# A change to a kernel

A Trainium2 kernel in Tile. Each change is traced through the code before it is run; then its result is given, and at the end why.

## The kernel

This version passes the check below. Parts that the changes do not touch are left out, as marked.

~~~python
from contextlib import ExitStack
import concourse.bass as bass
import concourse.tile as tile
from concourse import mybir
from concourse._compat import with_exitstack
from concourse.masks import make_identity
F32 = mybir.dt.float32
F16 = mybir.dt.float16
BF16 = mybir.dt.bfloat16
I32 = mybir.dt.int32
U16 = mybir.dt.uint16
AF = mybir.ActivationFunctionType
# ... lines 13 to 44 left out
):
    nc = tc.nc
    P = 128
    N, D = x.shape
    H = a_src1.shape[0]
    E = src.shape[0]
    NT = N // P
    DC = D // P
    HALF = D // 2
    EC = E // P
    EH = EC // 2
    HK = DC // 2
    HN = N // 2
    SQ = 32
    L, R = slice(0, HALF), slice(HALF, D)
    assert N == NT * P and NT == 4 and D == DC * P and E == EC * P and EC == 2 * EH and EH <= P
    assert N <= 512 and HALF <= 512 and DC == 2 * HK
    const = ctx.enter_context(tc.tile_pool(name="const", bufs=1))
    keep = ctx.enter_context(tc.tile_pool(name="keep", bufs=1))
    wpool = ctx.enter_context(tc.tile_pool(name="weights", bufs=1))
    hpool = ctx.enter_context(tc.tile_pool(name="hpool", bufs=2))
    small = ctx.enter_context(tc.tile_pool(name="small", bufs=4))
    qpool = ctx.enter_context(tc.tile_pool(name="qpool", bufs=4))
    drows = ctx.enter_context(tc.tile_pool(name="drows", bufs=2, space=bass.MemoryType.DRAM))
# ... lines 69 to 72 left out
    bc = ctx.enter_context(tc.tile_pool(name="bc", bufs=1, space=bass.MemoryType.PSUM))
    mm = counting.enter_context(tc.tile_pool(name="mm0", bufs=3, space=bass.MemoryType.PSUM))
    held = counting.enter_context(tc.tile_pool(name="held", bufs=2, space=bass.MemoryType.PSUM))
    def row_bcast(ap_row):
        return bass.AP(tensor=ap_row.tensor, offset=ap_row.offset, ap=[[0, P], [1, D]])
    idx_i = ohp.tile([EH, 2, 2, P], I32, name="idx_i")
    for j, v in enumerate((dst, src)):
        nc.sync.dma_start(idx_i[:, j], v.rearrange("(r c p) -> c r p", p=P, c=EH))
    def load_x():
        t_ = hpool.tile([P, NT, D], F32, name="hs")
        for t in range(NT):
            nc.sync.dma_start(t_[:, t, :], x[t * P:(t + 1) * P, :])
# ... lines 85 to 95 stand in the diff
        def rest():
            nc.gpsimd.dma_start(W[h][0][:, :, R], m[HK * P:, R].rearrange("(k p) d -> p k d", p=P),
                                accum_op=ALU.add)
        return rest
    TH = 2 * P
    def third(rows_, k, n):
        return rows_[:, 2 * k:2 * k + 2, n * TH:(n + 1) * TH]
    def square(t_, j):
        return t_[:, j * 2 * TH:(j + 1) * 2 * TH].rearrange("p (k n) -> p k n", k=2)
    CHUNKS = {"w1": ((0, 3), (2, 5), (1, 4)), "w2": ((0, 1), (2, 3), (4, 5))}
    def add_up(o, i):
        nc.gpsimd.dma_start(o, i, accum_op=ALU.add)
    def thirds_of(m, slot, flat, rows_):
        chunks = CHUNKS[slot]
        def part(k, n):
            lo, hi = chunks[k]
            return m[lo * P:(hi + 1) * P, n * TH:(n + 1) * TH].rearrange("(k p) d -> p k d", p=P)[:, ::hi - lo]
        def load_rows(k):
            for j, c in enumerate(chunks[k]):
                nc.sync.dma_start(rows_[:, 2 * k + j, :], m[c * P:(c + 1) * P, :])
        def load_pairs():
            pair_ = flat(1)
            for j, (p, k0, k1, n) in enumerate((("P13", 0, 2, 2), ("P12", 0, 1, 0))):
                B_[p] = square(pair_, j)
                nc.sync.dma_start(B_[p], part(k0, n))
                add_up(B_[p], part(k1, n))
        def load_four(*names):
            four = flat(4)
            for j, p in enumerate(("P11", "P10")):
                B_[p] = square(four, j)
                if p in names:
                    nc.sync.dma_start(B_[p], part(0, 1))
            add_up(B_["P11"], part(1, 1))
        raw = {(k, n): third(rows_, k, n) for k in range(3) for n in range(3)}
        B_ = dict(P8=raw[0, 2], P9=raw[0, 0], P5=raw[0, 1], P14=raw[2, 1], P4=raw[2, 0], P0=raw[1, 2], P3=raw[2, 2],
                  P7=raw[1, 0], P1=raw[1, 1])
# ... lines 132 to 137 left out
        ops = dict(P2=op("P2", "P12", "P13", ALU.subtract), P6=op("P6", "P14", "P4", ALU.subtract),
                   P4=op("P4", "P13", "P4", ALU.add), P10=op("P10", "P5", "P1", ALU.add), P0=op("P0", "P12", "P0", ALU.add),
                   P1=op("P1", "P6", "P1", ALU.add), P3=op("P3", "P10", "P3", ALU.subtract), P7=op("P7", "P6", "P7", ALU.add))
        return B_, part, load_rows, load_pairs, load_four, ops
    def load_thirds(h):
        tiles = {}
# ... lines 144 to 147 left out
        rows_ = wpool.tile([P, DC, D], F32, name="w2r")
        B_, part, load_rows, load_pairs, load_four, ops = thirds_of(w1[:, h * D:(h + 1) * D], "w2", flat, rows_)
# ... lines 150 to 156 left out
    def load_second(h):
        B_, part, load_rows, load_pairs, load_four, ops = thirds_of(w2[h * D:(h + 1) * D, :], "w1", w1_sums.get, w1_rows)
        def load_rest():
            load_rows(1)
            add_up(B_["P1"], part(1, 2))
            load_rows(2)
            add_up(B_["P14"], part(0, 1))
            add_up(B_["P0"], B_["P12"])
            load_four("P11", "P10")
            add_up(B_["P10"], B_["P1"])
        ops["P7"] = lambda: add_up(B_["P7"], B_["P6"])
        return B_, ops, load_pairs, lambda: load_rows(0), load_rest
    def load_w1(h, slot="w2"):
        return load_w(W1, h, slot, w1[:, h * D:(h + 1) * D])
    def load_w2(h, slot):
        return load_w(W2, h, slot, w2[h * D:(h + 1) * D, :])
    def load_a(h, a_s, a_d):
        A[h] = []
        for name, a in (("a_s", a_s), ("a_d", a_d)):
            v = wpool.tile([P, D], F32, name=name)
            nc.sync.dma_start(v, row_bcast(a))
            A[h].append(v)
    x_sb = hpool.tile([P, NT, D], F32, name="hs")
    w1_rows = wpool.tile([P, DC, D], F32, name="w1r")
    w1_halves = {j: wpool.tile([P, HK, HALF], F32, name=f"w1t{j}") for j in (1, 2, 4)}
# ... lines 182 to 201 left out
    def sums_by_dma(W_, m, slot):
        lo_, hi_, t1_ = W_
        t2, t4 = (w1_halves[j] if slot == "w1" else wpool.tile([P, HK, HALF], F32, name=f"{slot}t{j}") for j in (2, 4))
# ... lines 205 to 208 left out
        return dict(P1=lo_[:, :, L], P2=hi_[:, :, L], P3=hi_[:, :, R], P4=t4, P5=t1_, P6=t2,
                    P7=lo_[:, :, R]), additions
# ... lines 211 to 216 left out
        for _ in range(n):
# ... lines 218 to 297 left out
    absent = keep.tile([P, NT, N], BF16, name="absent")
# ... lines 299 to 304 left out
    def left(aT, s):
        a11, a12 = aT[:, :HK, :HN], aT[:, HK:, :HN]
        a21, a22 = aT[:, :HK, HN:], aT[:, HK:, HN:]
        tt = nc.vector.tensor_tensor
        return dict(P1=a11, P2=a12, P3=s[:, 2], P4=a22, P5=s[:, 0], P6=s[:, 1], P7=a21), [
            lambda: tt(s[:, 0], a21, a22, op=ALU.subtract),
            lambda: tt(s[:, 1], s[:, 0], a11, op=ALU.subtract),
            lambda: tt(a21, a11, a21, op=ALU.subtract),
            lambda: tt(s[:, 2], a12, s[:, 1], op=ALU.add),
        ]
    def right(W_, slot):
        lo, hi, t1 = W_
        b11, t3, b21, b22 = lo[:, :, L], lo[:, :, R], hi[:, :, L], hi[:, :, R]
        t2, t4 = (w1_halves[j] if slot == "w1" else wpool.tile([P, HK, HALF], F32, name=f"{slot}t{j}") for j in (2, 4))
        tt = nc.vector.tensor_tensor
        return dict(P1=b11, P2=b21, P3=b22, P4=t4, P5=t1, P6=t2, P7=t3), [
            lambda: tt(t2, t1, b22, op=ALU.add),
            lambda: tt(t4, t2, b21, op=ALU.add),
        ]
    def product(ps, A_, B_, p, i, start, between=None):
        for k in range(HK):
            if between and k == HK - 1:
                between()
            nc.tensor.matmul(ps[:, :HALF], A_[p][:, k, i * P:(i + 1) * P], B_[p][:, k, :],
                             start=start and k == 0, stop=k == HK - 1, skip_group_check=True)
    HS, AL, BC = {}, {}, {}
    def new_alpha(h):
        AL[h] = (wide[:, h % 2, :NT], small.tile([P, NT], F32, name="al_d"))
    def half_logits(h, t):
        return [lambda al=al, a=a, sign=sign: nc.vector.scalar_tensor_tensor(
            scr, HS[h][:, t, :], sign, a, op0=ALU.mult, op1=ALU.mult, accum_out=al[:, t:t + 1])
            for al, a, sign in zip(AL[h], A[h], (1.0, -1.0))]
    def logits(h, feats, t):
        for al, a, sign in zip(AL[h], A[h], (1.0, -1.0)):
# ... lines 339 to 346 stand in the diff
            def multiply():
                if start:
                    bank[i] = mm.tile([P, 512], F32, name="mm")
                product(bank[i], XA, B_, p, i, start)
            return multiply, lambda: empty(i, bank[i][:, :HALF])
        steps = [
            ("P1", True, lambda i, ps: nc.scalar.copy(hs[:, 2 + i, L], ps)),
            ("P2", False, lambda i, ps: nc.scalar.copy(hs[:, i, L], ps)),
            ("P6", True, lambda i, ps: tt(hs[:, i, R], hs[:, 2 + i, L], ps, op=ALU.add)),
            ("P7", True, lambda i, ps: tt(hs[:, 2 + i, R], hs[:, i, R], ps, op=ALU.add)),
            ("P4", False, lambda i, ps: tt(hs[:, 2 + i, L], hs[:, i, R], ps, op=ALU.add)),
            ("P5", True, lambda i, ps: tt(hs[:, 2 + i, R], ps, hs[:, 2 + i, R], op=ALU.subtract)),
            ("P3", False, lambda i, ps: tt(hs[:, i, R], ps, hs[:, i, R], op=ALU.subtract)),
        ]
        return [pair(p, i, start, empty) for p, start, empty in steps for i in range(2)]
    STEPS = dict(P8=("a", (1, 2), 1.0), P13=("x", (1, 2), -1.0), P9=("b", (1, 0), 1.0), P2=("y", (0, 0), 1.0),
                 P4=("x", (1, 0), 1.0), P12=("y", (1, 0), -1.0), P6=("x", (1, 1), 1.0), P0=("y", (1, 2), 1.0),
# ... lines 364 to 370 stand in the diff
            chain, o, sign = STEPS[p]
            copied = fresh and o not in begun
            begun.add(o)
            def multiply(between=None):
                first = chain not in bank
                if first:
                    bank[chain] = mm.tile([P, 512], F32, name="mm")
                for i in range(2):
                    for k in range(2):
                        if between and i == k == 1:
                            between()
                        nc.tensor.matmul(bank[chain][:, i * TH:(i + 1) * TH], A_[p][:, k, i * P:(i + 1) * P], B_[p][:, k, :],
                                         start=first and i == k == 0, stop=k == 1, skip_group_check=True)
            def empty():
                ps = bank[chain].rearrange("p (i n) -> p i n", i=2)
# ... lines 386 to 393 stand in the diff
                    nc.vector.tensor_tensor(out(o), out(o), ps, op=ALU.add if sign > 0 else ALU.subtract)
            return multiply, empty
        return [step(p) for p in order]
    def project_by_thirds(h, A_, B_):
        HS[h] = hpool.tile([P, NT, D], F32, name="hs")
        new_alpha(h)
# ... lines 400 to 407 stand in the diff
            def multiply(between=None):
                if start:
                    bank[i] = mm.tile([P, 512], F32, name="mm")
                product(bank[i], A_, B_, p, i, start, between)
            def empty():
                a, ps = acc(i), bank[i][:, :HALF]
                if new:
                    nc.vector.tensor_scalar(a, ps, 1.0, None, op0=ALU.mult)
                else:
                    nc.vector.tensor_tensor(a, a, ps, op=ALU.subtract if p == "P7" else ALU.add)
            return multiply, empty
        steps = [
            ("P1", True, lambda i: u2[:, i, :], True),
            ("P2", False, lambda i: h2[:, i, L], False),
            ("P6", True, lambda i: u2[:, i, :], False),
            ("P7", True, lambda i: h2[:, 2 + i, R], False),
            ("P4", False, lambda i: h2[:, 2 + i, L], False),
            ("P5", True, lambda i: h2[:, 2 + i, R], False),
            ("P3", False, lambda i: h2[:, i, R], False),
        ]
        return [pair(p, i, *rest) for p, *rest in steps for i in range(2)]
    def weight_sums():
# ... lines 430 to 434 left out
        B_, additions1 = sums_by_dma(W1[1], w1[:, D:2 * D], "w2")
# ... lines 436 to 438 left out
    b1T = const.tile([P, H * DC], F32, name="b1T")
    nb1T = const.tile([P, H * DC], F32, name="nb1T")
    def counted(t, ps):
        nc.scalar.copy(cnt[:, t, :], ps[:, :N])
        nc.scalar.activation(absent[:, t, :], ps[:, :N], AF.Relu, bias=far, scale=NO_EDGE)
# ... lines 444 to 449 left out
    def first_projection(h, XA, B_, between):
        HS[h] = hs = hpool.tile([P, NT, D], F32, name="hs")
        new_alpha(h)
        bank = {}
        def step(p, over, i, out, op):
            def multiply():
                if over is None:
                    bank[p, i] = (held if p == "P1" else mm).tile([P, 512], F32, name="held" if p == "P1" else "mm")
                else:
                    bank[p, i] = bank[over, i]
                product(bank[p, i], XA, B_, p, i, over is None)
            def empty():
                ps, o = bank[p, i][:, :HALF], out(i)
                if op is None:
                    nc.scalar.copy(o, ps)
                else:
                    nc.vector.tensor_tensor(o, o, ps, op=op)
# ... lines 467 to 476 left out
        def firsts():
            for k in range(HK):
                if k == HK - 1:
                    between()
                for i in range(2):
                    if k == 0:
                        bank["P1", i] = held.tile([P, 512], F32, name="held")
                    nc.tensor.matmul(bank["P1", i][:, :HALF], XA["P1"][:, k, i * P:(i + 1) * P], B_["P1"][:, k, :],
                                     start=k == 0, stop=k == HK - 1, skip_group_check=True)
        items = [step(p, over, i, out, op) for p, over, out, op in steps for i in range(2)]
        for i, multiply in enumerate((firsts, lambda: None)):
# ... lines 488 to 494 left out
    def row_out(h):
        turned = small.tile([P, SQ], F32, name="turned", bufs=1)
        nc.vector.transpose(turned, wide[:, h % 2, :])
        row = drows.tile([NT, P], F32, name="drow")
        for j in range(P // SQ):
            nc.sync.dma_start(row[:, j * SQ:(j + 1) * SQ], turned[j * SQ:j * SQ + NT, :])
        BC[h] = qpool.tile([P, N], F32, name="q")
        r = row[:, :]
        nc.sync.dma_start(BC[h], bass.AP(tensor=r.tensor, offset=r.offset, ap=[[0, P], [1, N]]))
    def lift(h, t):
        q = BC[h] if 0 < h < H and t + 1 == NT else qpool.tile([P, N], F32, name="q")
        nc.scalar.activation(q, BC[h][:, :N], AF.Identity, bias=AL[h][1][:, t:t + 1], scale=-1.0)
        return q
    def leak(q):
        nc.vector.scalar_tensor_tensor(q, q, NEG_SLOPE, q, op0=ALU.mult, op1=ALU.min)
    def rank(q, t):
        nmax = small.tile([P, 1], F32, name="nmax")
        nc.vector.tensor_tensor_reduce(out=q, in0=q, in1=(cnt if folded else absent)[:, t, :], scale=1.0,
                                       scalar=-NO_EDGE / 2 if folded else -NO_EDGE, op0=ALU.add, op1=ALU.min, accum_out=nmax)
        if folded:
            dens[t] = small.tile([P, 1], F32, name="den")
            nc.scalar.activation(q, q, AF.Exp, bias=nmax, scale=-1.0, accum_out=dens[t])
        else:
            nc.scalar.activation(q, q, AF.Exp, bias=nmax, scale=-1.0)
        return q
# ... lines 520 to 523 left out
    def fold_count(t):
        nc.vector.tensor_tensor(cnt[:, t, :], absent[:, t, :], cnt[:, t, :], op=ALU.subtract)
# ... lines 526 to 530 left out
    XA, xsums = left(xT, xS)
# ... lines 532 to 537 left out
    if not general:
# ... lines 539 to 569 left out
        def sources(chunks, between):
# ... lines 571 to 611 left out
        pos, made, quarter, waiting = 0, set(), EC // NT, []
        for n, batch in enumerate(batches):
# ... lines 614 to 616 left out
            sources(kinds(batch, False), waiting)
# ... lines 618 to 623 left out
            while n < len(wants) and pos < wants[n]:
                if pos == wholes:
                    pairs = projection(1, XA, B1)
                    items += [(m, e, False) for m, e in pairs[:4]]
                multiply, empty, on_vector = items[pos]
                multiply()
                if on_vector:
                    waiting.append(empty)
# ... lines 632 to 659 left out
    else:
# ... lines 661 to 676 left out
        for m, e, _ in items:
# ... lines 678 to 681 left out
        pairs = projection(1, XA, B1)
# ... lines 683 to 692 left out
    mm = ctx.enter_context(tc.tile_pool(name="mm", bufs=5, space=bass.MemoryType.PSUM))
    late = ctx.enter_context(tc.tile_pool(name="late", bufs=1))
    h2 = late.tile([P, NT, D], F32, name="h2")
    pass_ = late.tile([P, 2, 2 * TH], F32, name="pass")
    veiled = absent.rearrange("p t n -> p (t n)").bitcast(F32).rearrange("p (j n) -> p j n", j=2)
    passed = [t_[:, j] for t_ in (pass_, veiled) for j in range(2)]
    u2 = pass_.rearrange("p j n -> p (j n)")[:, :2 * HALF].rearrange("p (i n) -> p i n", i=2)
    gT = late.tile([P, DC, N], F32, name="gT")
    gS = late.tile([P, 3, HK, HN], F32, name="gS")
# ... lines 702 to 704 left out
    def weigh(q, t, scale=True):
        if folded:
            den = dens.pop(t)
        else:
            den = small.tile([P, 1], F32, name="den")
            nc.vector.scalar_tensor_tensor(q, q, 1.0, cnt[:, t, :], op0=ALU.mult, op1=ALU.mult,
                                           accum_out=den)
        rden = small.tile([P, 1], F32, name="rden")
        nc.vector.tensor_scalar(rden, den, EPS_DEN, None, op0=ALU.add)
        nc.vector.reciprocal(rden, rden)
        if scale:
            nc.vector.tensor_scalar(q, q, rden, None, op0=ALU.mult)
        return rden
    def turn(q, t):
        ps = tr.tile([P, 512], F32, name="tr")
        for s in range(NT):
            nc.tensor.transpose(ps[:, s * P:(s + 1) * P], q[:, s * P:(s + 1) * P], ident)
        nc.scalar.copy(PT[:, :, t * P:(t + 1) * P], ps[:, :N].rearrange("p (s d) -> p s d", d=P))
    parted = {}
    def turn_out(q, t, rden=None):
        if rden is not None:
            nc.scalar.activation(q, q, AF.Copy, scale=rden)
        apart = pS[:, t].rearrange("p k n -> p (k n)") if t < 3 else work.tile([P, N], F32, name="nr")
        apart = apart.bitcast(U16)
        nc.scalar.copy(apart.rearrange("p (h n) -> p h n", h=2), q.bitcast(U16).rearrange("p (n h) -> p h n", h=2))
        parted[t] = work.tile([P, N], F32, name="zr", bufs=3).bitcast(U16)
        nc.sync.dma_start(parted[t].rearrange("p (j d) -> p j d", d=P), apart, transpose=True)
    def turn_in(t):
        nc.scalar.copy(PT.rearrange("p s n -> p (s n)").bitcast(U16).rearrange("p (s n h) -> p s n h", s=NT, h=2)[
            :, :, t * P:(t + 1) * P, :], parted.pop(t).rearrange("p (h s d) -> p s d h", h=2, s=NT))
    def elu(h, c, z, cols, name, spare=None):
        j = h * DC + c
# ... lines 737 to 739 left out
        nc.scalar.activation(neg, z, AF.Relu, bias=nb1T[:, j:j + 1], scale=-1.0)
        nc.scalar.activation(pos, z, AF.Relu, bias=b1T[:, j:j + 1])
        nc.scalar.activation(neg, neg, AF.Exp, scale=-1.0)
        return lambda: nc.vector.scalar_tensor_tensor(gT[:, c, cols], neg, -1.0, pos, op0=ALU.add, op1=ALU.add)
    def aggregate(h, c):
        ps = mm.tile([P, 512], F32, name="mm")
        for s in range(NT):
            nc.tensor.matmul(ps[:, :N], HS[h][:, s, c * P:(c + 1) * P], PT[:, s, :],
# ... lines 748 to 750 left out
    def left_sums(h):
        hs = HS[h]
        a11, a12, a21, a22 = hs[:, :2, L], hs[:, 2:, L], hs[:, :2, R], hs[:, 2:, R]
        s1, s2, s4 = (gS.rearrange("p a k n -> p a (k n)")[:, j, :].rearrange("p (k n) -> p k n", k=2)
                      for j in range(3))
        tt = nc.vector.tensor_tensor
        return dict(P1=a11, P2=a12, P3=s4, P4=a22, P5=s1, P6=s2, P7=a21), [
            lambda: tt(s1, a21, a22, op=ALU.subtract),
            lambda: tt(s2, s1, a11, op=ALU.subtract),
            lambda: tt(a21, a11, a21, op=ALU.subtract),
            lambda: tt(s4, a12, s2, op=ALU.add),
        ]
    def right_sums():
        b11, b12, b21, b22 = PT[:, :2, near], PT[:, :2, far_], PT[:, 2:, near], PT[:, 2:, far_]
        t1, t2, t4 = pS[:, 0], pS[:, 1], pS[:, 2]
        tt = nc.vector.tensor_tensor
        return dict(P1=b11, P2=b21, P3=b22, P4=t4, P5=t1, P6=t2, P7=b12), [
            lambda: tt(t1, b11, b12, op=ALU.add),
            lambda: tt(t2, t1, b22, op=ALU.add),
# ... lines 770 to 782 stand in the diff
            zr = work.tile([P, N], F32, name="zr", bufs=3)
            bank = {}
            def part(p, over=None):
                if over is None:
                    bank[p] = mm.tile([P, 512], F32, name="mm")
                else:
                    bank[p] = bank[over]
                for k in range(2):
                    nc.tensor.matmul(bank[p][:, :HN], A_[p][:, k, c * P:(c + 1) * P], B_[p][:, k, :],
                                     start=over is None and k == 0, stop=k == 1, skip_group_check=True)
                return bank[p][:, :HN]
            nc.scalar.copy(u, part("P1"))
            if h == c == 0:
                logarithm(slice(1, NT))
            if behind:
                behind = behind[0]()
            tt(u, u, part("P6"), op=ALU.add)
            tt(w, u, part("P7"), op=ALU.add)
# ... lines 801 to 816 stand in the diff
        return behind[0]()
    load_a(1, a_src1[1], a_dst1[1])
    gF, xF = gT.rearrange("p c n -> p (c n)"), xS.rearrange("p a k n -> p (a k n)")
    RELOAD = 5
    stored = xdram.tile([P, RELOAD * 2 * TH], F32, name="xd")
    def x_thirds():
        a = {(i, k): xT[:, 2 * k:2 * k + 2, i * TH:(i + 1) * TH] for i in range(2) for k in range(3)}
        X = dict(P2=a[0, 0], P4=a[1, 2], P0=a[1, 1], P8=a[0, 2], P13=a[0, 1], P9=a[1, 0])
        X.update({p: square(gF, j) for j, p in enumerate(("P7", "P1", "P3", "P14", "P11"))})
        X.update({p: square(xF[:, lo:], 0) for lo, p in ((0, "P10"), (D, "P6"), (D + 2 * TH, "P12"), (D + 4 * TH, "P5"))})
        def op(o, u, v, how):
# ... lines 828 to 831 left out
        early = [op(X["P7"], a[0, 0], a[0, 1], minus), op(X["P1"], X["P7"], a[0, 2], minus),
                 op(X["P6"], a[1, 2], X["P1"], minus), op(X["P3"], a[0, 2], a[0, 0], minus), negative(X["P14"], a[0, 2], a[1, 2]),
                 op(xT[:, :HK, HN:], xT[:, :HK, :HN], xT[:, :HK, HN:], minus), op(X["P11"], a[0, 1], a[1, 1], plus)]
        store = lambda: nc.sync.dma_start(stored, gF[:, :RELOAD * 2 * TH])
        late_ = dict(P10=op(X["P10"], X["P1"], a[1, 1], minus), P8=op(X["P8"], a[1, 0], a[1, 2], minus), P13=negative(X["P13"], a[0, 0], a[1, 2]),
                     P9=op(X["P9"], a[1, 0], a[1, 1], minus), P12=negative(X["P12"], a[0, 0], a[1, 1]),
                     P5=op(X["P5"], X["P10"], X["P8"], plus))
        return X, early, store, late_
    def reload_x():
        nc.sync.dma_start(gF[:, :RELOAD * 2 * TH], stored)
    AA, lsums = left_sums(0)
    BB, rsums = right_sums()
    some_logits = half_logits(1, 2)
    def give(t):
        weigh(q[t], t)
        turn_out(q[t], t)
    done = {n: (lambda n=n: pairs[n][1]()) for n in range(4, 13)}
    beside = {4: [lambda: give(0)], 5: [done[4]], 6: [done[5]], 7: [done[6], lambda: give(1)],
              8: [done[7], lambda: leak(q[3]), lambda: rank(q[3], 3), lambda: turn_in(0)], 9: [lambda: give(2), done[8]],
              10: [lambda: give(3), lambda: turn_in(1), done[9]], 11: [done[10], lsums[0]],
              12: [done[11], lambda: turn_in(2), *lsums[1:3]], 13: [done[12], lambda: turn_in(3), lambda: logarithm(slice(0, 1)), *rsums[:2]]}
    for n in range(4, 14):
        pairs[n][0]()
# ... lines 855 to 864 stand in the diff
    besides = [lsums[3], *some_logits]
# ... lines 866 to 872 stand in the diff
            for j, p in enumerate(names)})
        def op(o, u, v, how):
            return lambda: nc.vector.tensor_tensor(G[o], u, v, op=how)
        def negative(o, u, v):
            return lambda: nc.vector.scalar_tensor_tensor(G[o], u, -1.0, v, op0=ALU.mult, op1=ALU.subtract)
        plus, minus = ALU.add, ALU.subtract
        return G, dict(P8=op("P8", a[1, 0], a[1, 2], minus), P13=negative("P13", a[0, 0], a[1, 2]),
                       P14=negative("P14", a[0, 2], a[1, 2]), P3=op("P3", a[0, 2], a[0, 0], minus),
                       P12=negative("P12", a[0, 0], a[1, 1]), P9=op("P9", a[1, 0], a[1, 1], minus),
                       P7=op("P7", a[0, 0], a[0, 1], minus), P1=op("P1", G["P7"], a[0, 2], minus),
                       P6=op("P6", a[1, 2], G["P1"], minus), P10=op("P10", G["P1"], a[1, 1], minus),
                       P5=op("P5", G["P9"], G["P6"], minus), P11=op("P11", a[0, 1], a[1, 1], plus))
    def attended(k):
        b1_, b2_ = (wpool.tile([P, HK, HALF], F32, name=f"w2t{j}").rearrange("p k n -> p (k n)") for j in (2, 4))
        nc.sync.dma_start(b1_[:, :D], w2[(H - 1) * D + k * P:(H - 1) * D + (k + 1) * P, :])
        nc.sync.dma_start(b2_[:, :D], row_bcast(a_src2[0]))
        for b, cols in ((b2_, L), (b1_, R)):
            nc.sync.dma_start(b[:, D:], row_bcast(a_dst2[0])[:, cols])
        def times(cols, a, sign, out):
            return lambda: nc.vector.scalar_tensor_tensor(
# ... lines 893 to 902 stand in the diff
            A[H] = []
            for j, a in ((2, a_src2[0]), (4, a_dst2[0])):
                v = wpool.tile([P, HK, HALF], F32, name=f"w2t{j}").rearrange("p k n -> p (k n)")[:, :D]
# ... lines 906 to 986 stand in the diff
            AA, sums3 = left_sums(h + 1)
            for n in range(15):
                pairs[n][0]()
                for p in {0: ("P6", "P2"), 1: ("P4",), 4: ("P10",), 5: ("P0",), 6: ("P1",), 9: ("P7",),
                          12: ("P3",)}.get(n, ()):
                    sums[p]()
                if n == 5:
                    BB, rsums_ = right_sums()
                    sums3 += rsums_
                if n in (2, 3, 5, 6, 8, 9, 10):
                    for _ in range(2 if n == 8 else 1):
                        sums3.pop(0)()
                if n in (11, 13):
                    logits(h + 2, HS[h + 2], 2 + (n - 11) // 2)
                if n in in_third:
                    in_third.pop(n)()
                if n in (12, 14):
                    sums2.pop("P2" if n == 12 else "P6")()
# ... lines 1005 to 1011 stand in the diff
            pairs = projection(h + 2, XA, B_)
            for n in range(14):
                pairs[n][0]()
                if n == 0:
                    for f in attend:
                        f()
                if n in (1, 3):
                    sums[n // 2]()
                if n == 1:
                    AA, sums3 = left_sums(h + 1)
                pairs[n][1]()
                if n in (1, 2, 4):
                    turn_in((n + 2) // 2)
                if n == 5:
                    BB, sums3 = right_sums()
                if 1 <= n < 9:
                    sums3.pop(0)()
                if n == 0:
                    XB, early, store, late_ = x_thirds()
                if n in (2, 3, 5, 6, 7, 8, 9):
                    early.pop(0)()
                if n == 9:
                    store()
                if n in (10, 12):
# ... lines 1036 to 1042 stand in the diff
            B2, sums2 = right(W2[H - 1], "w1")
    xr = load_x()
    b2_bc = w1_rows[:, 0, :]
    nc.sync.dma_start(b2_bc, row_bcast(b2))
    AL[H] = (al2[:, 0, :], al2[:, 1, :])
    GA, gsums = left(gT, gS)
    nc.vector.tensor_tensor(V[:, :, 1], V[:, :, 1], V2, op=ALU.add)
    finish = []
    parts = [(h2[:, 2 + i, L], i, ALU.add) for i in range(2)] + [
        (h2[:, j + i, R], i, ALU.subtract) for j in (2, 0) for i in range(2)]
    def fold(parts):
        for part, i, op in parts:
            nc.vector.tensor_tensor(part, part, u2[:, i, :], op=op)
    for c in range(DC):
        finish.append(aggregate(H - 1, c))
        if c:
            finish.pop(0)()
        if 0 < c < 5:
            logits(H, h2, c - 1)
        if c in (2, 4):
            sums2.pop(0)()
# ... lines 1064 to 1069 left out
    pairs = second(GA, B2)
    pairs[0][0]()
    for c in range(4):
        add_rows(V[:, c, :], gT[:, c, :], c, every, True, c == 3)
    pairs[1][0]()
    pairs[0][1]()
    finish.pop(0)()
# ... lines 1077 to 1086 left out
    BC[H] = bc.tile([P, 512], F32, name="bc")
# ... lines 1088 to 1100 left out
        (m0, e0), (m1, e1) = pairs[2 * n:2 * n + 2]
# ... lines 1102 to 1127 left out
    y = hpool.tile([P, NT, D], F32, name="hs")
# ... lines 1129 to 1162 left out
def kernel(**inputs):
# ... lines 1164 to 1169 left out
    arrays, args = {}, []
    for name in _INS:
        a = _np.ascontiguousarray(inputs[name])
        arrays[f"in_{name}_dram"] = a
        args.append(nc.dram_tensor(f"in_{name}_dram", a.shape, _mybir.dt.from_np(a.dtype), kind="ExternalInput").ap())
    for i, (shape, dtype) in enumerate(_OUTS):
        dt = _mybir.dt.from_np(_np.dtype(dtype))
        args.append(nc.dram_tensor(f"out_{i}_dram", shape, dt, kind="ExternalOutput").ap())
# ... lines 1178 to 1182 left out
~~~

## The check

Each version is built for the chip and then run in the instruction-level simulator with its race detector on. The run must end, and the outputs must be finite and agree with the reference within bounds. A version can fail by a data race, a semaphore race, a deadlock, NaN or inf, wrong values, a read of memory that it has not written, or a refusal by the build. The simulator fills memory that was never written with NaN and refuses most reads of bytes that still belong to an earlier tile. Tile gives a tile its slot at its first write; tiles of one tag take their slots in the order in which the code first writes them, while other ready work may be reordered; a deadlock over slots is found when the kernel is built. The race detector takes semaphore waits and drains, with what follows from them, as order. Queue order serves between TensorE's matmuls and transposes, except in the row-tile case below; on another engine it does not order a compute instruction's write after an earlier compute instruction's read, whatever the distance. It also counts as data races, when nothing orders them, two engines on one PSUM bank and 32-partition quadrant, reads included; two matmuls from different row tiles of one tiling mode into one bank and quadrant; and two Pool instructions in which different Q7 cores both read or both write the same 16 partitions, the cores being counted from each operand's start partition. A wait on an engine's compute instruction covers its earlier compute instructions. Most reads of SBUF or PSUM bytes last written under another tensor's name are refused, padding included.

## Change 1, to the kernel above

~~~diff
--- before.py
+++ after.py
@@ -85,11 +85,11 @@
         return t_
     W1, W2, A = {}, {}, {}
     def load_w(W, h, slot, m):
-        t1 = wpool.tile([P, HK, HALF], F32, name=f"{slot}t1")
+        t1 = w1_halves[1] if slot == "w1" else wpool.tile([P, HK, HALF], F32, name=f"{slot}t1")
         upper = m[:HK * P, :].rearrange("(k p) d -> p k d", p=P)
         nc.sync.dma_start(t1, upper[:, :, L])
         nc.gpsimd.dma_start(t1, upper[:, :, R], accum_op=ALU.add)
-        rows_ = wpool.tile([P, DC, D], F32, name=f"{slot}r")
+        rows_ = w1_rows if slot == "w1" else wpool.tile([P, DC, D], F32, name=f"{slot}r")
         W[h] = [rows_[:, :HK], rows_[:, HK:], t1]
         for k in range(DC):
             nc.sync.dma_start(W[h][k // HK][:, k % HK, :], m[k * P:(k + 1) * P, :])
@@ -339,8 +339,10 @@
             nc.vector.scalar_tensor_tensor(scr, feats[:, t, :], sign, a, op0=ALU.mult,
                                            op1=ALU.mult, accum_out=al[:, t:t + 1])
     def projection(h, XA, B_):
-        HS[h] = hs = hpool.tile([P, NT, D], F32, name="hs")
+        HS[h] = hpool.tile([P, NT, D], F32, name="hs")
         new_alpha(h)
+        return by_halves(HS[h], XA, B_)
+    def by_halves(hs, XA, B_):
         bank = {}
         tt = nc.vector.tensor_tensor
         def pair(p, i, start, empty):
@@ -364,7 +366,7 @@
                  P1=("z", (0, 1), -1.0), P10=("y", (1, 1), -1.0), P5=("z", (1, 1), 1.0), P14=("x", (0, 1), -1.0),
                  P11=("y", (0, 1), 1.0), P7=("x", (0, 0), -1.0), P3=("y", (0, 2), -1.0))
     def by_thirds(dest, A_, B_, order, fresh, by_dma=()):
-        bank, begun = {}, set()
+        bank, begun, free = {}, set(), list(passed)
         def out(o):
             return dest[:, 2 * o[0]:2 * o[0] + 2, o[1] * TH:(o[1] + 1) * TH]
         def step(p):
@@ -386,8 +388,8 @@
                 if copied:
                     nc.scalar.activation(out(o), ps, AF.Copy, scale=sign)
                 elif o in by_dma:
-                    passed.append(passed.pop(0))
-                    part = passed[-1].rearrange("p (i n) -> p i n", i=2)
+                    free.append(free.pop(0))
+                    part = free[-1].rearrange("p (i n) -> p i n", i=2)
                     nc.scalar.activation(part, ps, AF.Copy, scale=sign)
                     nc.gpsimd.dma_start(out(o), part, accum_op=ALU.add)
                 else:
@@ -400,8 +402,8 @@
         return by_thirds(HS[h], A_, B_, ("P8", "P13", "P9", "P2", "P4", "P12", "P6", "P0", "P1", "P10", "P5", "P14", "P11", "P7", "P3"),
                          True)
     def second_by_thirds(h, A_, B_):
-        return by_thirds(h2, A_, B_, ("P8", "P13", "P2", "P4", "P12", "P9", "P6", "P0", "P1", "P10", "P5", "P14", "P11", "P7", "P3"),
-                         h == 0, ((0, 0), (0, 1), (0, 2)))
+        return by_thirds(h2, A_, B_, ("P13", "P2", "P8", "P4", "P12", "P9", "P6", "P0", "P1", "P14", "P10", "P5", "P11", "P7", "P3"),
+                         False, ((1, 2), (0, 0), (0, 2)) if h + 2 < H else ((1, 2),))
     def second(A_, B_):
         bank = {}
         def pair(p, i, start, acc, new):
@@ -770,13 +772,12 @@
             lambda: tt(b12, b12, b22, op=ALU.add),
             lambda: tt(t4, t2, b21, op=ALU.add),
         ]
-    def mixed(h, A_, B_, fill, ends):
+    def mixed(h, A_, B_, fill, ends=()):
         tt = nc.vector.tensor_tensor
         behind = []
-        def some(n):
-            for f in fill[:n]:
+        def some(c, j):
+            for f in fill[c][j]:
                 f()
-            del fill[:n]
         for c in range(HK):
             u = work.tile([P, HN], F32, name="u")
             w = work.tile([P, HN], F32, name="w")
@@ -801,16 +802,16 @@
             for f in behind[:1]:
                 f()
             near_l = elu(h, c, part("P2", over="P1"), near, "l")
-            some(1)
+            some(c, 0)
             tt(zr[:, far_], part("P5"), w, op=ALU.subtract)
-            for f in behind[1:] + ends[:1] * (c == HK - 1):
+            for f in behind[1:] + list(ends[:1]) * (c == HK - 1):
                 f()
             tt(zr[:, near], u, part("P4", over="P7"), op=ALU.add)
             near_l()
-            for f in ends[1:] * (c == HK - 1):
+            for f in list(ends[1:]) * (c == HK - 1):
                 f()
             tt(u, part("P3", over="P5"), u, op=ALU.subtract)
-            some(-(-len(fill) // (2 * (HK - c) - 1)))
+            some(c, 1)
             def others(c=c, u=u, zr=zr):
                 return [elu(h, HK + c, zr, slice(0, N), "r", spare=zr), elu(h, c, u, far_, "l", spare=u)]
             behind = [others]
@@ -855,10 +856,8 @@
         for f in beside[n]:
             f()
         if n == 10:
-            B2, sums2, load_pairs, load_first, load_rest = load_second(0)
-            load_pairs()
-            load_first()
-            load_rest()
+            load_w2(0, "w1")()
+            B2, pending = right(W2[0], "w1")
     pairs[13][1]()
     for f in rsums[2:]:
         f()
@@ -866,7 +865,7 @@
     def g_thirds(h):
         a = {(i, k): gT[:, c::HK, i * TH:(i + 1) * TH] for i in range(2) for k, c in enumerate((0, 2, 1))}
         hs, gs = HS[h].rearrange("p t n -> p (t n)"), gS.rearrange("p j k n -> p (j k n)")
-        ends = absent.rearrange("p t n -> p (t n)").bitcast(F32) if h else pass_.rearrange("p j n -> p (j n)")
+        ends = absent.rearrange("p t n -> p (t n)").bitcast(F32)
         G = dict(P2=a[0, 0], P4=a[1, 2], P0=a[1, 1])
         G.update({p: square(t_, j) for t_, names in (
             (ends, ("P8", "P13")), (gs, ("P12", "P9", "P7", "P1")), (hs, ("P14", "P3", "P6", "P10", "P5", "P11")))
@@ -893,10 +892,18 @@
                 scr[:, cols], b1_[:, cols], sign, a, op0=ALU.mult, op1=ALU.mult, accum_out=out[:, k:k + 1])
         return [times(slice(0, D), b2_[:, :D], 1.0, V[:, :, 0]), times(L, b2_[:, D:], -1.0, V[:, :, 1]),
                 times(R, b1_[:, D:], -1.0, V2)]
-    behind, in_second, in_third = [sums2.pop("P2")], [], {}
+    behind, in_second, in_third = [], [], {}
     attend = []
+    def score(t):
+        q[t] = lift(h + 1, t)
+    def scored(t):
+        leak(q[t])
+        rank(q[t], t)
+    def out_by_dma(t):
+        turn_out(q[t], t, weigh(q[t], t, scale=False))
     for h in range(H - 1):
         last = h + 2 == H
+        q = {}
         if 0 < h and not last:
             B3, rest_of_thirds, sums = load_thirds(h + 2)
         elif h:
@@ -906,81 +913,122 @@
                 nc.sync.dma_start(v, row_bcast(a))
                 A[H].append(v)
             last_sum = load_w2(H - 1, "w2")
-        G, gsums = g_thirds(h)
         halves = [half_logits(h + 1, t) for t in ((0, 1) if h else (0, 1, 3))]
-        besides[2:2] = [s_ for s_, _ in halves] + [lambda: row_out(h + 1)]
-        finish = mixed(h, AA, BB, besides + [d_ for _, d_ in halves] + behind, [gsums[p] for p in ("P8", "P13")])
-        besides, behind = [], []
+        sources, targets = zip(*halves)
+        row = [lambda: row_out(h + 1)]
         if h == 0:
+            GA, gsums = left(gT, gS)
+            finish = mixed(0, AA, BB, [[besides[:1], [besides[1], sources[0]]], [[sources[1]], [sources[2]] + row],
+                                       [besides[2:], list(targets)]])
             load_w1(2)()
-        if not last:
-            load_a(h + 2, a_src1[h + 2], a_dst1[h + 2])
-            attend = attended(h)
-        pairs = second_by_thirds(h, G, B2)
-        q = {}
-        def score(t):
-            q[t] = lift(h + 1, t)
-        def scored(t):
-            leak(q[t])
-            rank(q[t], t)
-        def out_by_dma(t):
-            turn_out(q[t], t, weigh(q[t], t, scale=False))
-        def sum_up(*names):
-            return [gsums[p] for p in names]
-        def of_b(*names):
-            return [sums2.pop(p) for p in names if p in sums2]
-        def at(f, *args):
-            return [lambda: f(*args)]
-        plan = {0: of_b("P6") + sum_up("P14") + finish[:1], 1: of_b("P4") + finish[1:] + sum_up("P12"), 2: sum_up("P9", "P7"),
-                3: sum_up("P1") + of_b("P1") + at(score, 0), 4: sum_up("P6"), 5: at(scored, 0) + at(score, 1), 6: sum_up("P3"),
-                7: at(scored, 1) + at(score, 2), 8: sum_up("P10", "P5"), 9: at(scored, 2) + at(score, 3),
-                10: sum_up("P11"), 11: at(scored, 3) + of_b("P3")}
-        behind_it = {1: of_b("P7")}
-        def also(n, *what):
-            plan[n] = plan.get(n, []) + list(what)
-        if h == 0:
-            for t, n in enumerate((2, 4, 6, 8)):
-                also(n, *at(fold_count, t))
-        for n, f in zip((3, 6), in_second):
-            also(n, f)
-        if 0 < h and not last:
-            for n, f in zip((6, 12, 12), attend):
+            load_a(2, a_src1[2], a_dst1[2])
+            attend = attended(0)
+            pairs = by_halves(h2, GA, B2)
+            for m, _ in pairs[:2]:
+                m()
+            pairs[0][1]()
+            for f in finish:
+                f()
+            gsums[0]()
+            pairs[1][1]()
+            gsums[1]()
+            pending[0]()
+            pairs[2][0]()
+            gsums[2]()
+            pairs[3][0]()
+            gsums[3]()
+            pending[1]()
+            pairs[2][1]()
+            pairs[3][1]()
+            fold_count(0)
+            score(0)
+            for n in range(2, 7):
+                (m0, e0), (m1, e1) = pairs[2 * n:2 * n + 2]
+                m0()
+                m1()
+                if n < 6:
+                    scored(n - 2)
+                if n < 5:
+                    score(n - 1)
+                if n == 6:
+                    turn_in(0)
+                    out_by_dma(2)
+                e0()
+                if 3 < n < 6:
+                    out_by_dma(n - 4)
+                if n == 6:
+                    out_by_dma(3)
+                    B2, sums2, load_pairs, load_first, load_rest = load_second(1)
+                    load_pairs()
+                    load_first()
+                    load_rest()
+                e1()
+                if n < 5:
+                    fold_count(n - 1)
+        else:
+            G, gsums = g_thirds(h)
+            def of_b(*names):
+                return [sums2.pop(p) for p in names if p in sums2]
+            amid = [[], of_b("P6", "P2"), behind] if h == 1 else [of_b("P1"), [], of_b("P4")]
+            finish = mixed(h, AA, BB, [[[sources[0]], [sources[1]] + amid[0]], [row, [targets[0]] + amid[1]], [amid[2], [targets[1]]]],
+                           [gsums[p] for p in ("P13", "P8")])
+            behind = []
+            if not last:
+                load_a(h + 2, a_src1[h + 2], a_dst1[h + 2])
+                attend = attended(h)
+            pairs = second_by_thirds(h, G, B2)
+            def sum_up(*names):
+                return [gsums[p] for p in names]
+            def at(f, *args):
+                return [lambda: f(*args)]
+            plan = {0: of_b("P6") + sum_up("P14") + finish[:1], 1: finish[1:] + of_b("P4") + sum_up("P12"), 2: sum_up("P9", "P7"),
+                    3: sum_up("P1") + at(score, 0), 4: sum_up("P6"), 5: at(scored, 0) + at(score, 1), 6: of_b("P1") + sum_up("P10"),
+                    7: at(scored, 1) + at(score, 2), 8: sum_up("P5") + of_b("P3"), 9: at(scored, 2) + at(score, 3),
+                    10: sum_up("P11"), 11: at(scored, 3), 12: [], 13: sum_up("P3")}
+            if h > 1:
+                plan[0][1:1] = [plan[13].pop()]
+            behind_it = {1: of_b("P7")}
+            def also(n, *what):
+                plan[n] = plan.get(n, []) + list(what)
+            for n, f in zip((8, 10), in_second):
                 also(n, f)
-        for n, (multiply, empty) in enumerate(pairs):
-            if last and n == 14:
-                turn(q[2], 2)
-                weigh(q[3], 3)
-                multiply(lambda: turn(q[3], 3))
-                turn_in(1)
-            else:
-                multiply()
-            for f in plan.get(n, []):
-                f()
-            if last and n in (7, 9, 11):
-                weigh(q[(n - 7) // 2], (n - 7) // 2)
-                if n < 11:
-                    turn_out(q[(n - 7) // 2], (n - 7) // 2)
-            if last and n == 12:
-                turn_in(0)
-            if not last and n == 13:
-                turn_in(0)
-            empty()
-            for f in behind_it.get(n, []):
-                f()
-            if last:
-                continue
-            if n in (7, 9, 11, 13):
-                out_by_dma((n - 7) // 2)
-            if n == 5:
-                B2, sums2, load_pairs, load_first, load_rest = load_second(h + 1)
-                load_pairs()
-            if n == 13:
-                if 0 < h:
+            if not last:
+                for f in attend:
+                    also(13, f)
+            for n, (multiply, empty) in enumerate(pairs):
+                if last and n == 14:
+                    turn(q[2], 2)
+                    multiply(lambda: turn(q[3], 3))
+                else:
+                    multiply()
+                for f in plan.get(n, []):
+                    f()
+                if last and n in (7, 9, 11):
+                    weigh(q[(n - 7) // 2], (n - 7) // 2)
+                    if n < 11:
+                        turn_out(q[(n - 7) // 2], (n - 7) // 2)
+                if last and n > 11:
+                    if n < 14:
+                        turn_in(n - 12)
+                    if n == 13:
+                        weigh(q[3], 3)
+                empty()
+                if not last and n == 13:
+                    turn_in(0)
+                for f in behind_it.get(n, []):
+                    f()
+                if last:
+                    continue
+                if n in (7, 9, 11, 14):
+                    out_by_dma(min(n - 7, 6) // 2)
+                if n == 5:
+                    B2, sums2, load_pairs, load_first, load_rest = load_second(h + 1)
+                    load_pairs()
+                if n == 14:
                     rest_of_thirds()
                     reload_x()
-                load_first()
-            if n == 14:
-                load_rest()
+                    load_first()
+                    load_rest()
         in_second = []
         if 0 < h and not last:
             pairs = project_by_thirds(h + 2, XB, B3)
@@ -1005,7 +1053,6 @@
                 pairs[n][1]()
                 if n in (1, 2, 4):
                     turn_in((n + 2) // 2)
-            behind = [sums2.pop("P4"), sums2.pop("P1")]
             assert not sums3
         elif not last:
             B_, sums = right(W1[h + 2], "w2")
@@ -1036,7 +1083,7 @@
                     logits(h + 2, HS[h + 2], 2 + (n - 10) // 2)
                 if n == 13:
                     late_["P10"]()
-                    behind = [sums2.pop("P6"), sums2.pop("P2"), late_["P8"]]
+                    behind = [late_["P8"]]
                     in_second, in_third = [late_["P13"], late_["P9"]], {2: late_["P12"], 7: late_["P5"]}
         else:
             last_sum()
~~~

### Trace

1. Hunks in order.
- `load_w`: slot "w1" now takes `w1_halves[1]` and `w1_rows`.
- `projection`: the body moves into `by_halves(hs, XA, B_)`.
- `by_thirds`: a local `free = list(passed)` replaces rotation of `passed`.
- `second_by_thirds`: new order, `fresh=False`, other `by_dma` sets.
- `mixed`: `fill[c][j]`, and `ends=()` as default.
- `beside` at n == 10: plain `load_w2(0, "w1")()` plus `right`.
- `g_thirds`: `ends` is always `absent`.
- Loop body: h == 0 uses `by_halves(h2, GA, B2)`; h >= 1 has a new plan.
- Project loops: two tails of `behind` change.

2. Are the new names legal? `HALF` is used as at most 512, the chunk tables reach 5, so DC = 6, HK = 3, D = 768, TH = 256. `t1` is [P,3,384] and `w1_rows` is [P,6,768], equal to the shapes replaced. No new tag appears. `sources` rebinds an earlier inner function whose printed call is already past. `list(ends[:1]) * (c == HK - 1)` works on a tuple.

3. Does `load_w2(0, "w1")()` at n == 10 overwrite weights in use? Pairs 4 to 13 multiply B1, built by `sums_by_dma(W1[1], ..., "w2")`, in another slot. The same tile objects receive the load, so Tile orders it against older reads. t1 becomes b11+b12, and the rest adds the lower right rows into `lo[:, :, R]`, which is what `right` names t3. Its two lambdas are `pending[0]` (t2 = t1+b22) and `pending[1]` (t4 = t2+b21).

4. `mixed` at h = 0. Three trips with two lists each; `fill` is 3 by 2. c=0: lsums[3] runs at j=0, before `part("P3")` reads s4. Then besides[1] (source t=2) and source t=0. c=1: source 1; then source 3 followed by `row_out(1)`. All four columns of `wide` exist before the transpose. c=2: the target logits 2, 0, 1, 3, before `load_a(2)` replaces A's tiles.

5. h = 0 second projection. P1 needs `gT[:, :3, :256]`; all three `near_l()` have run in `mixed`. `finish` then writes chunk 5 and the far half of chunk 2, before `gsums[0]` reads a21 and a22. gsums[1] reads s0 and a11. gsums[2] overwrites a21 only after gsums[0]. gsums[3] reads s1. The gS slots s1, s2, s4 of `left_sums(0)` were last read inside `mixed`, already emitted. P6 at pairs 4 and 5 finds s1 and t2 ready; P7, P4 and P3 find modified a21, t4 and s2.

6. PSUM chain of `by_halves`: the P1 copies (pairs[0][1], pairs[1][1]) precede the P2 matmuls that add with start False. `empty` looks up `bank[i]` late: pairs[2][1] and [3][1] run before pair 4 rebinds it. For n = 2..6, m0, m1, e0, e1 run in order; P4 adds on P7's bank after P7's empty, and P3 on P5's. Two new banks at a time out of five. The seven empties write all of h2: (2+i,L), (i,L), (i,R), (2+i,R). P1 and P2 write by copy, P6 and P7 write from earlier results, and P5 reads (2+i,R) that P7 wrote. So h2 is initialised and `fresh=False` later is right.

7. Attention of h = 1 in that block. fold_count(0), score(0); n=2: scored(0), score(1), fold_count(1); n=3: scored(1), score(2), fold_count(2); n=4: scored(2), score(3), fold_count(3); n=5: scored(3). Each fold precedes its rank. The q tiles are BC[1] and three more, with q[3] = BC[1]: four slots. `dens` has at most four live. `zr` has bufs=3: parts 0, 1, 2 are out; part 3 comes after `turn_in(0)` has been emitted, so its slot can be freed. `turn_in` 1, 2, 3 follow at n = 1, 2, 4 of the projection, before `right_sums` at 5.

8. `folded` is set in lines left out; the last unfolded weigh (n == 10) and the logarithm calls keep their places.

9. Does `load_second(1)` at n == 6 hit live weights? It follows the two P3 multiplies, the last users of B2; the DMAs write the same rows tile. How `w1_sums` is laid out is not printed.

10. g_thirds for h >= 1. P8 and P13 sit in `absent`, whose last reader is fold_count(3) at h = 0. The ends P13 and P8 read chunks 0,3 and 1,4; at c = 2, `behind[1:]` has just finished chunk 1's far half. Neither needs chunks 2 or 5.

11. Run the order P13 P2 P8 P4 P12 P9 P6 P0 P1 P14 P10 P5 P11 P7 P3 against STEPS. Chain x: P13 P4 P6 P14 P7; chain y: P2 P12 P0 P10 P11 P3; z: P1 P5; a: P8; b: P9. Every chain keeps its old internal order, so the running sums mean the same. Five chains, five banks.

12. A sums: P14 at 0 for use at 9; finish complete at 1, then P12 for 4; P9, P7 at 2; P1 at 3; P6 at 4 for 6; P10 at 6 for 10; P5 at 8 for 11, after P9 and P6; P11 at 10 for 12; P3 at 13 for 14. For h = 2, `plan[13].pop()` moves P3 to 0; its inputs a[0,2] and a[0,0] exist. `plan[12]` and `plan[13]` stay lists.

13. B sums. h = 1: P6, P2 in `mixed`, P4 at plan 1 before multiply 3, P7's DMA behind 1, P1 at 6 before 8, P3 at 8 before 14. P6 reads P4 before it is replaced. The DMA into P10 from P1 was emitted in `load_rest`, before P1's op. h = 2: P2 and P6 are popped at 12 and 14 of the project loop, then P1 and P4 in `mixed`. No key is popped twice, since `of_b` tests membership. `load_pairs` at n = 5 rewrites P12, P13 after multiply 4 and after the ops reading them.

14. `free` slots. h = 1 by_dma steps: P13 → pass 0, P2 → pass 1, P8 → veiled 0, P0 → veiled 1, P7 → pass 0, P3 → pass 1. Veiled 0 is P8's operand, but the copy reads the bank that P8's matmuls wrote, so those reads are over; veiled 1 is P13's, used first. Taken as the last head, h = 2 uses three: P13, P8, P0. Accumulating DMAs on (1,2) are unordered by queue alone, per the Trainium skill's DMA page ("Two DMAs through the same engine are not ordered"); all name h2 tiles, and Tile waits between them.

15. Late x sums: P8 (dest a[0,2], reads a[1,0], a[1,2]) in `mixed(1)` at c = 2, ahead of P9 at n = 10, which replaces a[1,0]. P13 at 8. P10 is done earlier, P5 later. `reload_x` at 14 comes after the P3 sum at 13, gT's last reader. `attend` at 13 reads w2t2 and w2t4 before `rest_of_thirds` at 14. parted: 0, 1, 2 at 7, 9, 11; turn_in(0) at 13; part 3 at 14, within three slots.

16. Last h: turn_out 0, 1 at 7, 9; turn_in at 12, 13; q[2] weighed at 11, q[3] at 13, both before the transposes at 14.

17. Weighing: no fault is met in printed lines. The riskiest new access is the copy of P8's product into `absent`, which holds P8's operand; `nc.scalar.activation(part, ps, AF.Copy, scale=sign)` depends on the finished matmuls and closes it. The next risk is h2's first write, closed by the by_halves steps. Remaining doubt lies in the hidden layout of `w1_sums`. The forecast is a pass.

Verdict before the run: it passes the check (chance of passing: 85 in 100).

### Result

The version passed the check. It also gave the right result on a Trainium2 chip.

## Why change 1 passed

A near version deadlocked:

~~~text
DeadlockException: Deadlock detected!
Tile w1t1_1040 (needed by I-1041, InstDMACopy from kernel.py::90) is waiting for a slot of tag 'w1t1' (without tag= or offset=, a tile's tag is its name) of pool 'weights' (bufs=1); all of that tag's slots are held by w1t1_103.
If the tiles on a line above must be live at the same time, raise bufs= for their tag or give some of them another tag.
  line 1225, in kernel: with _tile.TileContext(nc) as tc:
~~~

From that version to this one:

~~~diff
--- before.py
+++ after.py
@@ -86,9 +86,9 @@
     W1, W2, A = {}, {}, {}
     def load_w(W, h, slot, m):
-        t1 = wpool.tile([P, HK, HALF], F32, name=f"{slot}t1")
+        t1 = w1_halves[1] if slot == "w1" else wpool.tile([P, HK, HALF], F32, name=f"{slot}t1")
         upper = m[:HK * P, :].rearrange("(k p) d -> p k d", p=P)
         nc.sync.dma_start(t1, upper[:, :, L])
         nc.gpsimd.dma_start(t1, upper[:, :, R], accum_op=ALU.add)
-        rows_ = wpool.tile([P, DC, D], F32, name=f"{slot}r")
+        rows_ = w1_rows if slot == "w1" else wpool.tile([P, DC, D], F32, name=f"{slot}r")
         W[h] = [rows_[:, :HK], rows_[:, HK:], t1]
         for k in range(DC):
~~~

The easiest place to break is `load_w2(0, "w1")()` at `n == 10`. Of the printed calls it is the only one that gives `load_w` the slot "w1". The names `w1_rows` and `w1_halves` are bound once to tiles of pool `weights` (bufs=1) and are used again later: `load_second(1)` writes `w1_rows`, and `b2_bc = w1_rows[:, 0, :]` comes after that.

The near version created a second tile here. `w1t1_1040` waited for the one slot of tag `w1t1`, held by `w1t1_103`. Tile releases a tile only after all its accessors. Some accessor of `w1t1_103` likely follows the new load, through `w1_sums`, whose layout is left out, so neither tile could go first. The message names the two tiles and `I-1041`, not that later accessor.

`t1 = w1_halves[1] if slot == "w1" else ...` writes the existing tile, so no new slot is asked for and Tile orders the load after its earlier accesses. `rows_ = w1_rows if slot == "w1" else ...` does the same for tag `w1r`; that half alone was not run. The old kernel filled this storage at that point with `load_second(0)`, so no printed line asked for a second tile of either tag.

The deciding rule, one slot per tag freed after all accessors, comes from the message and from how Tile releases tiles.

The trace in hindsight. The forecast was right. Step 3 decided it: "The same tile objects receive the load, so Tile orders it against older reads." It did not say that a fresh tile of a bufs=1 tag would deadlock against the later uses, and step 17 ranked a different access as riskiest, so the real risk was closed only in part.

Apart from step 14's count for h = 2, the recounted plans, rotations, chain orders and slot counts agree with the code.

Steps 8 and 9 rested on left-out lines, the setting of `folded` and the layout of `w1_sums`. Step 14 took h=2 as the last head ("h = 2 uses three"), although H is not printed. The pass settles the doubt over `w1_sums` for the inputs run.

To carry over. When a change makes a loader run for a slot whose bufs=1 tiles are already bound to long-lived names, check whether it calls `tile()` again or reuses those objects, and look for accesses through the old names after the new load.
